# A change to a kernel

A Trainium2 kernel in raw Bass. Each change is traced through the code before it is run; then its result is given, and at the end why.

## The inputs

From the reference program:

~~~python
kernel_name = 'mk_metaformer_d2_conv_nchw2048_r4_3d731f'
~~~

The reference program's inputs, by name, type and shape:

~~~text
x: float32 [16, 512, 24, 12]
L0_conv_pe_W: float32 [512, 192]
L0_conv_pe_b: float32 [192]
L0_conv_ln_g: float32 [192]
L0_conv_ln_b: float32 [192]
L0_conv_in_W: float32 [192, 768]
L0_conv_conv_w: float32 [384, 1, 3]
L0_conv_conv_b: float32 [384]
L0_conv_xproj_W: float32 [384, 80]
L0_conv_dt_W: float32 [48, 384]
L0_conv_dt_b: float32 [384]
L0_conv_A_log: float32 [384, 16]
L0_conv_D_param: float32 [384]
L0_conv_out_W: float32 [384, 512]
L0_ffn_gate_up_proj: float32 [4, 512, 1024]
L0_ffn_down_proj: float32 [4, 512, 512]
L1_conv_pe_W: float32 [512, 192]
L1_conv_pe_b: float32 [192]
L1_conv_ln_g: float32 [192]
L1_conv_ln_b: float32 [192]
L1_conv_in_W: float32 [192, 768]
L1_conv_conv_w: float32 [384, 1, 3]
L1_conv_conv_b: float32 [384]
L1_conv_xproj_W: float32 [384, 80]
L1_conv_dt_W: float32 [48, 384]
L1_conv_dt_b: float32 [384]
L1_conv_A_log: float32 [384, 16]
L1_conv_D_param: float32 [384]
L1_conv_out_W: float32 [384, 512]
L1_ffn_router_gate: float32 [8, 512]
L1_ffn_expert_gate_up: float32 [8, 512, 512]
L1_ffn_expert_down: float32 [8, 256, 512]
~~~

## The kernel

This version passes the check below. Parts that the changes do not touch are left out, as marked.

~~~python
from contextlib import ExitStack
import concourse.bass as bass
import numpy as np
from concourse import mybir
P = 128
B, CH, H, W = 16, 512, 24, 12
S = H * W
T = B * S
KC = CH // P
HID, INNER, NS, RANK = 192, 384, 16, 48
HH = HID // 2
JC = INNER // P
L = 9
NT = B * L
TT = NT // 2
IB = B // 2
ROWT = S // 3
NROW = T // ROWT
XG = 8
GR = 6
NG = NROW // GR
XR = 3 * GR
TILES = T // P
E0, I0 = 4, 512
E1, I1 = 8, 256
CN = 288
NC = T // E0 // CN
EJ = TILES // E0
PIECE = 1024
PE0 = KC * (2 * I0 + CH) // PIECE
PE1 = (KC * 2 * I1 + 2 * CH) // PIECE
NP0, NP1 = E0 * PE0, E1 * PE1
MT = 2 * TILES + E1
ZT = 4
XSR = 4
GRING = 4
TB = (6, 7, 0)
def metaformer(nc, x, c_mat, c_ind, c_up, c_rout, pe_W, vec_hid, in_W, vec_inner, a_log, xproj, dt_W, out_W,
               w_ffn, router, out):
    f32, f32r, i32 = mybir.dt.float32, mybir.dt.float32r, mybir.dt.int32
    ALU, ACT, AX = mybir.AluOpType, mybir.ActivationFunctionType, mybir.AxisListType
    ds = bass.ds
    bc_dram = nc.dram_tensor("bc_dram", (2, 2 * NS, NT), f32, kind="Internal").ap()
    stat_dram = nc.dram_tensor("stat_dram", (2, E0, EJ * P), f32, kind="Internal").ap()
    xs_dram = nc.dram_tensor("xs_dram", (MT * P, CH), f32, kind="Internal").ap()
    y_dram = nc.dram_tensor("y_dram", (MT * P, CH), f32, kind="Internal").ap()
    ctx = ExitStack()
    with ctx:
        def sb(name, shape, dt=f32, life=ctx):
            return life.enter_context(nc.sbuf_tensor("sb_" + name, shape, dt))
        def sem(name):
            return ctx.enter_context(nc.semaphore(name))
        X = sb("X", [P, KC, T])
        mats = sb("mats", [P, 3, P])
        ident, ones, triu = mats[:, 0, :], mats[:, 1, :], mats[:, 2, :]
        eps = sb("eps", [P, 2])
        zero = sb("zero", [P, P])
        raw = sb("raw", [P, 2, PIECE])
        MV = sb("MV", [P, NROW, 2])
        ST6 = sb("ST6", [P, 2, GR, 6])
        SD = sb("SD", [P, NROW])
        RS = sb("RS", [P, NROW])
        PS = ctx.enter_context(nc.psum_tensor("ps", [P, 8, 512], f32))
        mix = ExitStack()
        before = nc.sbuf_bytes_remaining
        score = sb("score", [P, 2, TILES], f32, mix)
        pos = sb("pos", [P, 2, TILES], i32, mix)
        tile_expert = sb("tile_expert", [P, MT], i32, mix)
        tile_end = sb("tile_end", [P, E1], i32, mix)
        kept = before - nc.sbuf_bytes_remaining
        tables = ExitStack()
        R = {n: sb("R_" + n, [P, TILES, E1], f32, tables)
             for n in ("log", "e", "p", "oh1", "oh2", "t", "O", "pe")}
        q36 = {n: sb("q_" + n, [P, TILES], f32, tables) for n in ("mx", "sm", "rs", "m1", "m2", "k", "den", "pf")}
        scT = {n: sb("s_" + n, [P, E1, TILES], f32, tables) for n in ("tot", "inc", "exc", "cmp")}
        tables_end = nc.sbuf_bytes_remaining
        tables.close()
        gH = sb("gH", [TT, 2, CH], f32r, mix)
        gL = sb("gL", [TT, 2, CH], f32r, mix)
        upM = sb("upM", [TT, IB, S], f32r, mix)
        assert nc.sbuf_bytes_remaining <= tables_end
        MR = sb("MR", [P, 2 * TILES], f32, mix)
        statT = sb("statT", [2 * TILES, P], f32, mix)
        rw = sb("rw", [P, KC, E1], f32, mix)
        wbar = sb("wbar", [P, E1], f32, mix)
        body = ExitStack()
        mterm = sb("mterm", [P, NT], f32, body)
        pT = sb("pT", [P, KC, NT], f32, body)
        peW = sb("peW", [P, KC, HID], f32, body)
        vhid = sb("vhid", [TT, 3, HID], f32, body)
        inW = sb("inW", [HH, 2, 2 * INNER], f32, body)
        vinn = sb("vinn", [P, JC, 6], f32, body)
        alog = sb("alog", [P, JC, NS], f32, body)
        xpW = sb("xpW", [P, JC, RANK + 2 * NS], f32, body)
        dtW = sb("dtW", [RANK, INNER], f32, body)
        outW = sb("outW", [P, JC, CH], f32, body)
        tk = sb("tk", [TT, 2, HID], f32, body)
        mvh = sb("mvh", [TT, 2, 2], f32, body)
        sth = sb("sth", [TT, 2, 6], f32, body)
# ... lines 100 to 116 left out
        RI = sb("RI", [ROWT, NROW, 3], f32, patch)
        RM = sb("RM", [ROWT, NROW, 3], f32, patch)
        upS = sb("upS", [TT, IB, S], f32, patch)
        patch.close()
        scan_at = nc.sbuf_bytes_remaining
        db = sb("db", [P, 2, NS, NT], f32, body)
        hs = sb("hs", [P, NS, NT], f32, body)
        Bb = sb("Bb", [P, 2 * NS, NT], f32, body)
        a1 = sb("a1", [P, 2, NS, NT], f32, body)
        body.close()
        moe_in = ExitStack()
        XN = sb("XN", [P, TILES, CH], f32, moe_in)
        rout = sb("rout", [P, E1 + TILES + MT + E1 * TILES], f32, moe_in)
        e8 = {n: sb("e_" + n, [P, E1], f32, moe_in) for n in ("nt", "end", "base")}
        tcmp = sb("tcmp", [P, MT, E1 - 1], f32, moe_in)
        texp = sb("texp", [P, MT], f32, moe_in)
        nmr = sb("nmr", [P, TILES], f32, moe_in)
        moe_in_end = nc.sbuf_bytes_remaining
        moe_in.close()
        mix.close()
        ffn0 = ExitStack()
        w0 = [None, sb("w0_1", [P, 2, PE0 * PIECE], f32r, ffn0)]
        rmb = sb("rmb", [P, 2, CN], f32, ffn0)
        xr = sb("xr", [P, KC, CN], f32, ffn0)
        sg = sb("sg", [P, 2, CN], f32, ffn0)
        sb("pad0", [P, (nc.sbuf_bytes_remaining - scan_at) // 4], f32, ffn0)
        w0[0] = sb("w0_0", [P, 2, PE0 * PIECE], f32r, ffn0)
        xnH = sb("xnH", [P, KC, CN], f32r, ffn0)
        xnL = sb("xnL", [P, KC, CN], f32r, ffn0)
        itH = sb("itH", [P, KC, CN], f32r, ffn0)
        itL = sb("itL", [P, KC, CN], f32r, ffn0)
        ffn0.close()
        ffn1 = ExitStack()
# ... lines 150 to 174 left out
        x_loaded = [sem(f"x_loaded_{g}") for g in range(XG)]
        mixw, upm = sem("mix_weights"), sem("up_matrix")
        tp_ready, xtok_ready = sem("tp_ready"), sem("xtok_ready")
        st_done, mv_done, sd_ready = sem("st_done"), sem("mv_done"), sem("sd_ready")
# ... lines 179 to 187 left out
        a1_zero, scanned = sem("a1_zero"), sem("scanned")
        y_ready, og_ready, gh_ready, g_ready = sem("y_ready"), sem("og_ready"), sem("gh_ready"), sem("g_ready")
        up_ready, up_added = sem("up_ready"), sem("up_added")
        lt_ready, lt_free, lst_done, lmv_done = sem("lt_ready"), sem("lt_free"), sem("lst_done"), sem("lmv_done")
        lsd_ready, mr_ready = sem("lsd_ready"), sem("mr_ready")
        mrT, statT_ready, stats_out = sem("mrT"), sem("statT_ready"), sem("stats_out")
        dve = sem("dve_step")
        raw_loaded, split_step = [sem(f"raw_loaded_{r}") for r in range(2)], sem("split_step")
        w0_ready = sem("w0_ready")
        rm_loaded, rm_free, xr_done = sem("rm_loaded"), sem("rm_free"), sem("xr_done")
        xn_ready = sem("xn_ready")
        gu_ready, gu_free, sg_ready, sg_free = sem("gu_ready"), sem("gu_free"), sem("sg_ready"), sem("sg_free")
        it_step, it_ready = sem("it_step"), sem("it_ready")
        dn_ready, dn_free = sem("dn_ready"), sem("dn_free")
        wb_ready, wb_sb, rw_ready = sem("wb_ready"), sem("wb_sb"), sem("rw_ready")
        logit_ready, r_e, r_O, r_pre, r_tot = (sem("logit_ready"), sem("router_exp"), sem("router_onehot"),
                                               sem("router_prefix"), sem("router_totals"))
        routed, rexp_in, xnorm, nmr_ready = sem("routed"), sem("rexp_in"), sem("xnorm"), sem("nmr_ready")
        scattered = sem("scattered")
        w1_ready, slot_free = sem("w1_ready"), sem("slot_free")
        xs_loaded = [sem(f"xs_loaded_{r}") for r in range(XSR)]
        t_ready, xt_hi, xt_ready = sem("t_ready"), sem("xt_hi"), sem("xt_ready")
        g_up, sgt_ready, h_ready = sem("g_up"), sem("sgt_ready"), sem("h_ready")
        th_ready, ht_hi, ht_ready = sem("th_ready"), sem("ht_hi"), sem("ht_ready")
        d_ready, y_out, y_stored = sem("d_ready"), sem("y_out"), [sem("y_stored_0"), sem("y_stored_1")]
        g_loaded = [sem(f"g_loaded_{r}") for r in range(GRING)]
        gs_ready, gt_ready = sem("gs_ready"), sem("gt_ready")
        f_ready, f_added, stored = sem("f_ready"), sem("f_added"), sem("stored")
        def behind(engine, signal, i):
            if not isinstance(i, int) or i >= 2:
                engine.wait_ge(signal, i - 1)
        def images_before(tokens):
            return -(-tokens // S)
        block = ctx.enter_context(nc.Block())
        @block.sync
        def _(sp):
            sp.dma_start(mats[:, :, :], c_mat).then_inc(consts, 16)
            def load_mix_weights(l):
                for dst, src in ((ind[:, :], c_ind), (peW[:, :, :], pe_W[l]), (inW[:, :, :], in_W[l]),
                                 (vinn[:, :, :], vec_inner[l]), (alog[:, :, :], a_log[l]),
                                 (xpW[:, :, :], xproj[l]), (dtW[:, :], dt_W[l]), (outW[:, :, :], out_W[l])):
                    sp.dma_start(dst, src).then_inc(mixw, 16)
                sp.dma_start(vhid[:, :, :], vec_hid[l:l + 1].broadcast_to((TT, 3, HID))).then_inc(mixw, 16)
                sp.dma_start(upS[:, :, :], c_up).then_inc(mixw, 16)
            def exchange(l):
                sp.wait_ge(bc_ready, l + 1)
                sp.dma_start(bc_dram[l], bc[:, :]).then_inc(bc_out, 16)
                sp.wait_ge(bc_out, l * 16 + 16)
                sp.wait_ge(p_ready, l * 2 + 2)
                sp.dma_start(Bb[:, :, :], bc_dram[l:l + 1].broadcast_to((P, 2 * NS, NT))).then_inc(bc_in, 16)
            for b in range(B):
                if b == 2:
# ... lines 240 to 244 left out
            zrow = xs_dram.rearrange("(m p z) c -> m p (z c)", z=ZT, p=P)
            with sp.Fori(0, MT // ZT) as m:
                sp.dma_start(zrow[ds(m, 1)].rearrange("m p (a c) -> p (m a) c", c=P),
                             zero[:, :].unsqueeze(1).broadcast_to((P, ZT * CH // P, P))).then_inc(filled, 16)
            sp.wait_ge(statT_ready, 1)
            sp.dma_start(stat_dram.rearrange("a e (j t) -> (a e j) t", t=P), statT[:, :]).then_inc(stats_out, 16)
            sp.wait_ge(stats_out, 16)
            with sp.Fori(0, E0) as e:
                for c in range(NC):
                    sp.wait_ge(rm_free, e * NC + c + 1)
                    sp.dma_start(rmb[:, :, :],
                                 stat_dram[:, ds(e, 1), c * CN:(c + 1) * CN].rearrange("a e n -> e a n")
                                 .broadcast_to((P, 2, CN))).then_inc(rm_loaded, 16)
            sp.wait_ge(dn_free, E0 * NC + 1)
            load_mix_weights(1)
            sp.dma_start(rw[:, :, :], router).then_inc(upm, 16)
            exchange(1)
            sp.wait_ge(up_added, 2 * B + 2 * B)
            sp.wait_ge(g_ready, 2 + 2)
            sp.dma_start(rout[:, :], c_rout).then_inc(upm, 16)
            sp.wait_ge(scattered, 16 * 2 * TILES)
            xs_t = xs_dram.rearrange("(m p) c -> m p c", p=P)
            y_t = y_dram.rearrange("(m p) c -> m p c", p=P)
            def load(i, r):
                if not isinstance(i, int):
                    sp.wait_ge(t_ready, i - (XSR - 1))
                sp.dma_start(xs[:, r:r + 1, :], xs_t[i:i + 1].rearrange("m p c -> p m c") if isinstance(i, int)
                             else xs_t[ds(i, 1)].rearrange("m p c -> p m c")).then_inc(xs_loaded[r], 16)
            def store(i, r):
                sp.wait_ge(y_out, i + 1)
                sp.dma_start(y_t[ds(i, 1)].rearrange("m p c -> p m c"), ysb[:, r:r + 1, :]).then_inc(y_stored[r], 16)
            for i in range(XSR):
                load(i, i)
# ... lines 278 to 289 left out
        def _(pool):
            def split(p, dst_h, dst_l):
                r = p % 2
                pool.wait_ge(raw_loaded[r], 16 * (p // 2 + 1))
                pool.tensor_copy(dst_h, raw[:, r, :]).then_inc(split_step, 1)
                pool.wait_ge(split_step, 2 * p + 1)
                pool.tensor_tensor(dst_l, raw[:, r, :], dst_h.bitcast(f32), ALU.subtract).then_inc(split_step, 1)
                pool.wait_ge(split_step, 2 * p + 2)
                if p + 2 < NP0 + NP1:
                    pool.dma_start(raw[:, r, :], w_ffn[p + 2]).then_inc(raw_loaded[r], 16)
            def scan_inputs(l):
                pool.wait_ge(du_ready, l + 1)
                pool.wait_ge(bc_in, l * 16 + 16)
                for j in range(JC):
                    if j >= 2:
                        pool.wait_ge(scanned, l * JC + j - 1)
                    pool.tensor_tensor(db[:, j % 2, :, :], du[:, j:j + 1, :].broadcast_to((P, NS, NT)),
                                       Bb[:, 0:NS, :], ALU.mult).then_inc(db_ready, 1)
            pool.dma_start(raw[:, 0, :], w_ffn[0]).then_inc(raw_loaded[0], 16)
            pool.dma_start(raw[:, 1, :], w_ffn[1]).then_inc(raw_loaded[1], 16)
            scan_inputs(0)
            pool.wait_ge(y_ready, 1)
            for e in range(E0):
                if e == 1:
# ... lines 314 to 321 left out
            def split_expert(e):
                for q in range(PE1):
                    split(NP0 + e * PE1 + q, *(w1[:, 1 - e % 2, a, 2 * q:2 * q + 2, :].rearrange("p k n -> p (k n)")
                                               for a in range(2)))
                pool.sem_inc(w1_ready, 1)
            pool.wait_ge(y_ready, 2)
            split_expert(0)
            pool.wait_ge(routed, 2)
            pool.wait_ge(filled, 16 * (MT // ZT))
            for t in range(TILES):
                pool.wait_ge(xnorm, t + 1)
                for k in range(2):
                    pool.indirect_dma_start(
                        xs_dram, bass.IndirectOffsetOnAxis(ap=pos[:, k, t:t + 1], axis=0), XN[:, t, :], None)\
                        .then_inc(scattered, 16)
            pool.wait_ge(scattered, 16 * 2 * TILES)
# ... lines 338 to 353 left out
        def _(pe):
            def pool_patches(l, g):
                pe.wait_ge(ri_ready, l * 2 * NG + 2 * (g + 1))
                for t in range(g * GR, (g + 1) * GR):
                    for k in range(KC):
                        pe.matmul(PS[:, 4 + k // 2, (k % 2) * NT + 3 * t:(k % 2) * NT + 3 * t + 3],
                                  xtok[:, t % XR, k * P:(k + 1) * P], RI[:, t, :], start=True, stop=True)
                pe.matmul(PS[:, 3, 3 * g * GR:3 * (g + 1) * GR], ones[0:ROWT, :],
                          RM[:, g * GR:(g + 1) * GR, :].rearrange("p t a -> p (t a)"), start=True, stop=True)\
                    .then_inc(pooled, 1)
# ... lines 364 to 381 left out
            def mixer(l):
                pe.wait_ge(mixw, l * 160 + 160)
                pe.wait_ge(p_ready, l * 2 + 2)
                for tt in range(2):
                    for k in range(KC):
                        last = pe.matmul(PS[0:TT, tt, 0:HID], pT[:, k, tt * TT:(tt + 1) * TT], peW[:, k, :],
                                         start=k == 0, stop=k == KC - 1)
                last.then_inc(tok_ready, 1)
                pe.wait_ge(tk_ready, l + 1)
                for tt in range(2):
                    for h in range(2):
                        last = pe.transpose(PS[0:HH, 2, h * NT + tt * TT:h * NT + (tt + 1) * TT],
                                            tk[:, tt, h * HH:(h + 1) * HH], ident[0:TT, 0:TT])
                last.then_inc(tkT, 1)
                pe.wait_ge(tT_ready, l + 1)
                pe.wait_ge(mterm_ready, l + 1)
                pe.wait_ge(p_ready, l * 2 + 2)
                for m in range(2 * JC):
                    for h in range(2):
                        last = pe.matmul(PS[:, 3 + m // JC, (m % JC) * NT:(m % JC + 1) * NT],
                                         inW[:, h, m * P:(m + 1) * P], tT[:, h, :], start=h == 0, stop=h == 1)
                    if m % JC == JC - 1:
                        last.then_inc(xz_ready, 1)
                pe.wait_ge(u_ready, l + 1)
                for j in range(JC):
                    last = pe.matmul(PS[0:2 * NS, 5, 0:NT], xpW[:, j, RANK:], uu[:, j, :],
                                     start=j == 0, stop=j == JC - 1)
                last.then_inc(dbc_ready, 1)
                for j in range(JC):
                    last = pe.matmul(PS[0:RANK, 6, 0:NT], xpW[:, j, 0:RANK], uu[:, j, :],
                                     start=j == 0, stop=j == JC - 1)
                last.then_inc(dbc_ready, 1)
                pe.wait_ge(dl_ready, l + 1)
                for j in range(JC):
                    last = pe.matmul(PS[:, 7, j * NT:(j + 1) * NT], dtW[:, j * P:(j + 1) * P], dl[:, :],
                                     start=True, stop=True)
                last.then_inc(dt_ready, 1)
                for j in range(JC):
                    pe.wait_ge(hc_ready, l * JC + j + 1)
                    for n in range(NS):
                        last = pe.matmul(PS[:, 2, j * NT:(j + 1) * NT], ident, a1[:, j % 2, n, :],
                                         start=n == 0, stop=n == NS - 1)
                    last.then_inc(ysum, 1)
                pe.wait_ge(y_ready, l + 1)
                for tt in range(2):
                    for j in range(JC):
                        last = pe.matmul(PS[0:TT, tt, :], yy[:, j, tt * TT:(tt + 1) * TT], outW[:, j, :],
                                         start=j == 0, stop=j == JC - 1)
                last.then_inc(og_ready, 1)
            def upsample(l, b):
                for half in range(2):
                    if b:
                        pe.wait_ge(up_added, l * 2 * B + 2 * (b - 1) + half + 1)
                    for k in (2 * half, 2 * half + 1):
                        for g, first in ((gH, True), (gL, False)):
                            last = pe.matmul(PS[:, 2 + k, 0:S], g[:, b // IB, k * P:(k + 1) * P],
                                             upM[:, b % IB, :], start=first, stop=not first)
                    last.then_inc(up_ready, 1)
            def tile_transposes(l, q, view):
                if q >= len(TB):
                    pe.wait_ge(lt_free, l * TILES + q - len(TB) + 1)
                for k in range(KC):
                    last = pe.transpose(PS[:, TB[q % len(TB)], k * P:(k + 1) * P], view(k), ident)
                last.then_inc(lt_ready, 1)
            pe.wait_ge(consts, 16)
            patches(0)
# ... lines 448 to 450 left out
            for b in range(B):
                upsample(0, b)
                while q < TILES and images_before(E0 * P * (q // E0 + 1)) <= b:
                    pe.wait_ge(up_added, 2 * images_before(E0 * P * (q // E0 + 1)))
                    tile_transposes(0, q, lambda k: Xe[:, k, q % E0, (q // E0) * P:(q // E0 + 1) * P])
                    q += 1
            while q < TILES:
                pe.wait_ge(up_added, 2 * images_before(E0 * P * (q // E0 + 1)))
                tile_transposes(0, q, lambda k: Xe[:, k, q % E0, (q // E0) * P:(q // E0 + 1) * P])
                q += 1
            pe.wait_ge(mr_ready, 2)
            pe.transpose(PS[0:2 * TILES, 2, 0:P], MR[:, :], ident).then_inc(mrT, 1)
            def three(out_ap, wl, wh, xl, xh, start, stop):
                pe.matmul(out_ap, wh, xh, start=start, stop=False)
                pe.matmul(out_ap, wl, xh, start=False, stop=False)
                return pe.matmul(out_ap, wh, xl, start=False, stop=stop)
            pe.wait_ge(statT_ready, 1)
            with pe.Fori(0, E0 // 2) as ee:
# ... lines 469 to 487 left out
                                last = three(PS[:, 4 + h, 0:CN], w0[s][:, 1, o:o + P], w0[s][:, 0, o:o + P],
                                             itL[:, k, :], itH[:, k, :], k == 0, k == KC - 1)
                        last.then_inc(dn_ready, 1)
            patches(1)
            mixer(1)
            pe.wait_ge(upm, 16)
            pe.wait_ge(gh_ready, 1 + 1)
            pe.wait_ge(g_ready, 2 + 2)
            for k in range(KC):
                last = pe.matmul(PS[:, 1, 0:E1], ones, rw[:, k, :], start=k == 0, stop=k == KC - 1)
            last.then_inc(wb_ready, 1)
            pe.wait_ge(rw_ready, 1)
            pe.wait_ge(g_ready, 2 + 2)
            def router_tile(t):
                pe.wait_ge(up_added, 2 * B + 2 * images_before(P * (t + 1)))
                tile_transposes(1, t, lambda k: X[:, k, t * P:(t + 1) * P])
                for k in range(KC):
                    last = pe.matmul(PS[:, 1, t * E1:(t + 1) * E1], X[:, k, t * P:(t + 1) * P], rw[:, k, :],
                                     start=k == 0, stop=k == KC - 1)
                return last
            t = 0
            for b in range(B):
                upsample(1, b)
                while t < TILES and images_before(P * (t + 1)) <= b:
                    router_tile(t)
                    t += 1
            while t < TILES:
                last = router_tile(t)
                t += 1
            last.then_inc(logit_ready, 1)
            pe.wait_ge(r_O, 1)
            O = R["O"][:, :, :].rearrange("p t e -> p (t e)")
            pe.matmul(PS[:, 2, 0:TILES * E1], triu, O, start=True, stop=True).then_inc(r_pre, 1)
            pe.matmul(PS[:, 3, 0:TILES * E1], ones, O, start=True, stop=True).then_inc(r_pre, 1)
            pe.wait_ge(routed, 2)
            def transposes(i, turn, r, s):
                pe.wait_ge(xs_loaded[r], 16 * turn + 16)
                behind(pe, xt_ready, i)
                for k in range(KC):
                    last = pe.transpose(PS[:, s, k * P:(k + 1) * P], xs[:, r, k * P:(k + 1) * P], ident)
                last.then_inc(t_ready, 1)
            def slot_of(i):
                e = pe.value_load(tile_expert[0:1, i:i + 1] if isinstance(i, int) else tile_expert[0:1, ds(i, 1)],
                                  min_val=0, max_val=E1 - 1)
                return e, (e + 1) % 2
            def gate_up(i, s, slot, ks):
                for k in ks:
                    wh = w1[:, ds(slot, 1), 0, k, :]
                    wl = w1[:, ds(slot, 1), 1, k, :]
                    pe.matmul(PS[:, 2 + s, :], xtH[:, s, k, :], wh, start=k == 0, stop=False)
                    pe.matmul(PS[:, 2 + s, :], xtL[:, s, k, :], wh, start=False, stop=False)
                    last = pe.matmul(PS[:, 2 + s, :], xtH[:, s, k, :], wl, start=False, stop=k == KC - 1)
                return last
            def hidden_transposes(i, s):
                pe.wait_ge(h_ready, i + 1)
                behind(pe, ht_ready, i)
                for k in range(2):
                    last = pe.transpose(PS[:, 4 + s, k * P:(k + 1) * P], hh[:, s, k * P:(k + 1) * P], ident)
                last.then_inc(th_ready, 1)
            def down(i, s, slot):
                pe.wait_ge(ht_ready, i + 1)
                behind(pe, y_out, i)
                for k in range(2):
                    wh = w1[:, ds(slot, 1), 0, KC + k, :]
                    wl = w1[:, ds(slot, 1), 1, KC + k, :]
                    pe.matmul(PS[:, 6 + s, :], htH[:, s, k, :], wh, start=k == 0, stop=False)
                    pe.matmul(PS[:, 6 + s, :], htL[:, s, k, :], wh, start=False, stop=False)
                    last = pe.matmul(PS[:, 6 + s, :], htH[:, s, k, :], wl, start=False, stop=k == 1)
                last.then_inc(d_ready, 1)
# ... lines 557 to 570 left out
            transposes(0, 0, 0, 0)
            step(0, 0, 1, 0, first=True)
            for i in (1, 2, 3):
                step(i, i % 2, (i + 1) % XSR, (i + 1) // XSR)
# ... lines 575 to 581 left out
            for t in range(TILES):
# ... lines 583 to 585 left out
                for k in range(KC):
                    last = pe.transpose(PS[:, t % 4, k * P:(k + 1) * P], gt[:, t % 2, k * P:(k + 1) * P], ident)
                last.then_inc(f_ready, 1)
        @block.scalar
        def _(act):
            def patch_sd(l, g):
                act.wait_ge(mv_done, l * NROW + GR * (g + 1))
                act.activation(SD[0:ROWT, g * GR:(g + 1) * GR], MV[0:ROWT, g * GR:(g + 1) * GR, 1], ACT.Sqrt,
                               bias=eps[0:ROWT, 0:1]).then_inc(sd_ready, 1)
            def patches(l):
                for g in range(NG):
                    for t in range(g * GR, (g + 1) * GR):
                        act.wait_ge(tp_ready, l * NROW + t + 1)
                        if t >= XR and t % GR == 0:
                            act.wait_ge(pooled, l * NG + g - 2)
                        act.activation(xtok[:, t % XR, :], PS[0:ROWT, t % 3, :], ACT.Copy).then_inc(xtok_ready, 1)
                    if g:
                        patch_sd(l, g - 1)
                patch_sd(l, NG - 1)
                act.wait_ge(pooled, l * NG + NG)
                act.activation(mterm[:, :], PS[:, 3, 0:NT], ACT.Copy).then_inc(mterm_ready, 1)
            def mixer(l):
                act.wait_ge(var_h, l * 2 + 2)
                act.activation(sdh[:, :], mvh[:, :, 1], ACT.Sqrt, bias=eps[0:TT, 1:2]).then_inc(sd_h, 1)
                act.wait_ge(tkT, l + 1)
                act.activation(tT[:, :, :], PS[0:HH, 2, 0:2 * NT].rearrange("p (h t) -> p h t", h=2), ACT.Copy)\
                    .then_inc(tT_ready, 1)
                act.wait_ge(acc_ready, l + 1)
                act.activation(uu[:, :, :], acc[:, :, :], ACT.Silu).then_inc(u_ready, 1)
                act.wait_ge(xz_ready, l * 2 + 2)
                act.activation(sz[:, :, :], PS[:, 4, 0:JC * NT].rearrange("p (j t) -> p j t", j=JC), ACT.Silu)\
                    .then_inc(z_ready, 1)
                act.wait_ge(mixw, l * 160 + 160)
                act.activation(negA[:, :, :], alog[:, :, :], ACT.Exp).then_inc(ea_ready, 1)
                act.wait_ge(ab_ready, l + 1)
                act.activation(ab[:, :, :], ab[:, :, :], ACT.Exp, scale=-1.0).then_inc(ex_done, 1)
                act.wait_ge(ex_done, l * 2 + 1)
                act.activation(ab[:, :, :], ab[:, :, :], ACT.Ln, bias=1.0).then_inc(ex_done, 1)
                act.wait_ge(na_ready, l + 1)
                act.wait_ge(sp_ready, l + 1)
                act.wait_ge(a1_zero, l + 1)
                for j in range(JC):
                    if j >= 2:
                        act.wait_ge(ysum, l * JC + j - 1)
                    for n in range(NS):
                        last = act.activation(a1[:, j % 2, n, :].rearrange("p (b t) -> p b t", t=L)[:, :, 1:],
                                              delta[:, j, :].rearrange("p (b t) -> p b t", t=L)[:, :, 1:],
                                              ACT.Identity, scale=negA[:, j, n:n + 1], bias=1.0)
                    last.then_inc(a1_ready, 1)
                act.wait_ge(og_ready, l + 1)
                act.activation(gH[:, :, :], PS[0:TT, 0:2, :], ACT.Copy).then_inc(gh_ready, 1)
            patches(0)
            mixer(0)
            act.wait_ge(lmv_done, TILES)
            act.activation(SD[:, 0:TILES], MV[:, 0:TILES, 1], ACT.Sqrt, bias=eps[:, 1:2]).then_inc(lsd_ready, 1)
            act.wait_ge(mrT, 1)
            act.activation(statT[:, :], PS[0:2 * TILES, 2, 0:P], ACT.Copy).then_inc(statT_ready, 1)
            act.wait_ge(statT_ready, 1)
            act.wait_ge(stats_out, 16)
            with act.Fori(0, E0 * NC) as n:
                for m in range(KC):
                    act.wait_ge(gu_ready, n * KC + m + 1)
                    act.wait_ge(sg_free, n * KC + m + 1)
                    act.activation(sg[:, m % 2, :], PS[:, 2 * (m % 2), 0:CN], ACT.Silu).then_inc(sg_ready, 1)
            patches(1)
            mixer(1)
            act.wait_ge(wb_ready, 1)
            act.activation(wbar[:, :], PS[:, 1, 0:E1], ACT.Copy, scale=1.0 / CH).then_inc(wb_sb, 1)
            act.wait_ge(g_ready, 2 + 2)
            for t in range(TILES):
                act.wait_ge(lt_ready, TILES + t + 1)
                act.activation(XN[:, t, :], PS[:, TB[t % len(TB)], :], ACT.Copy).then_inc(lt_free, 1)
            act.wait_ge(lmv_done, TILES + TILES)
            act.activation(SD[:, 0:TILES], MV[:, 0:TILES, 1], ACT.Sqrt, bias=eps[:, 1:2]).then_inc(lsd_ready, 1)
            act.wait_ge(rexp_in, 1)
            act.activation(R["e"][:, :, :], R["t"][:, :, :], ACT.Exp).then_inc(r_e, 1)
            act.wait_ge(r_pre, 2)
            act.activation(scT["tot"][:, :, :], PS[:, 3, 0:TILES * E1].rearrange("p (t e) -> p e t", e=E1), ACT.Copy)\
                .then_inc(r_tot, 1)
            act.wait_ge(nmr_ready, 1)
            for t in range(TILES):
                act.activation(XN[:, t, :], XN[:, t, :], ACT.Identity, scale=RS[:, t:t + 1], bias=nmr[:, t:t + 1])\
                    .then_inc(xnorm, 1)
            def x_hi(i, s):
                act.wait_ge(t_ready, i + 1)
                behind(act, g_up, i)
                act.activation(xtH[:, s, :, :], PS[:, s, :].rearrange("p (k n) -> p k n", n=P), ACT.Copy)\
                    .then_inc(xt_hi, 1)
            def silu(i, s):
                act.wait_ge(g_up, i + 1)
                behind(act, h_ready, i)
                act.activation(sgt[:, s, :], PS[:, 2 + s, 0:512:2], ACT.Silu).then_inc(sgt_ready, 1)
            def h_hi(i, s):
                act.wait_ge(th_ready, i + 1)
                behind(act, d_ready, i)
                act.activation(htH[:, s, :, :], PS[:, 4 + s, 0:2 * P].rearrange("p (k n) -> p k n", n=P), ACT.Copy)\
                    .then_inc(ht_hi, 1)
            def y_copy(i, s, turn):
                act.wait_ge(d_ready, i + 1)
                if turn is not None:
                    act.wait_ge(y_stored[s], turn * 16)
                act.activation(ysb[:, s, :], PS[:, 6 + s, :], ACT.Copy).then_inc(y_out, 1)
            def step(i, s, turn, first=False, last=False):
                if not last:
                    x_hi(i + 1, 1 - s)
                if not first:
                    h_hi(i - 1, 1 - s)
                silu(i, s)
                if not first:
                    y_copy(i - 1, 1 - s, turn)
            act.wait_ge(scattered, 16 * 2 * TILES)
            x_hi(0, 0)
            step(0, 0, None, first=True)
            step(1, 1, None)
            step(2, 0, None)
# ... lines 701 to 704 left out
            step(MT - 2, 0, MT // 2 - 2)
            step(MT - 1, 1, MT // 2 - 1, last=True)
            h_hi(MT - 1, 1)
            y_copy(MT - 1, 1, MT // 2 - 1)
            for t in range(TILES):
                act.wait_ge(g_loaded[t % GRING], 32 * (t // GRING + 1))
                if t >= 2:
                    act.wait_ge(gt_ready, t - 1)
                act.activation(gs[:, t % 2, :], g1[:, t % GRING, :], ACT.Copy, scale=score[:, 0, t:t + 1])\
                    .then_inc(gs_ready, 1)
        @block.vector
        def _(v):
            steps = [0]
            def link(ins):
                steps[0] += 1
                ins.then_inc(dve, 1)
                v.wait_ge(dve, steps[0])
            def count(ins):
                steps[0] += 1
                return ins.then_inc(dve, 1)
            link(v.memset(zero[:, :], 0.0))
            link(v.memset(eps[:, 0:1], 1e-6))
            link(v.memset(eps[:, 1:2], 1e-5))
            def patch_weights(l, g):
                sl = slice(g * GR, (g + 1) * GR)
                v.wait_ge(mv_done, l * NROW + (g + 1) * GR)
                v.wait_ge(sd_ready, l * NG + g + 1)
                link(v.reciprocal(RS[0:ROWT, sl], SD[0:ROWT, sl]))
                ins = v.tensor_tensor(RI[:, sl, :], RS[0:ROWT, sl].unsqueeze(2).broadcast_to((ROWT, GR, 3)),
                                      ind[:, :].unsqueeze(1).broadcast_to((ROWT, GR, 3)), ALU.mult)
                ins.then_inc(ri_ready, 1)
                v.wait_ge(ri_ready, l * 2 * NG + 2 * g + 1)
                v.tensor_tensor(RM[:, sl, :], RI[:, sl, :],
                                MV[0:ROWT, sl, 0].unsqueeze(2).broadcast_to((ROWT, GR, 3)), ALU.mult)\
                    .then_inc(ri_ready, 1)
# ... lines 740 to 758 left out
            def mixer(l):
# ... lines 760 to 809 left out
                for j in range(JC):
# ... lines 811 to 817 left out
                    v.tensor_tensor_scan(flat(hs[:, :, :]), flat(a1[:, j % 2, :, :]), flat(db[:, j % 2, :, :]), 0.0,
                                         ALU.mult, ALU.add).then_inc(scanned, 1)
                    v.wait_ge(scanned, l * JC + j + 1)
                    v.tensor_tensor(a1[:, j % 2, :, :], hs[:, :, :], Bb[:, NS:, :], ALU.mult).then_inc(hc_ready, 1)
# ... lines 822 to 826 left out
                v.wait_ge(z_ready, l + 1)
                v.tensor_tensor(yy[:, :, :], yy[:, :, :], sz[:, :, :], ALU.mult).then_inc(y_ready, 1)
                v.wait_ge(gh_ready, l + 1)
                v.tensor_tensor(gL[:, :, :], PS[0:TT, 0:2, :], gH[:, :, :].bitcast(f32), ALU.subtract)\
                    .then_inc(g_ready, 1)
                v.wait_ge(g_ready, l * 2 + 2)
            def add_upsampled(l, b):
                for half in range(2):
                    v.wait_ge(up_ready, l * 2 * B + 2 * b + half + 1)
                    dst = X[:, 2 * half:2 * half + 2, b * S:(b + 1) * S]
                    v.tensor_tensor(dst, dst, PS[:, 2 + 2 * half:4 + 2 * half, 0:S], ALU.add).then_inc(up_added, 1)
            def token_stats(l, q, src, at, read):
                v.bn_stats(ST6[:, (q // GR) % 2, q % GR, :], src).then_inc(read, 1)
                if q % GR == GR - 1:
                    v.wait_ge(read, q + 1)
                    for i in range(q + 1 - GR, q + 1):
                        v.bn_aggr(MV[:, at(i), :], ST6[:, (i // GR) % 2, i % GR, :]).then_inc(lmv_done, 1)
            def first_stats(q):
                v.wait_ge(lt_ready, q + 1)
                token_stats(0, q, PS[:, TB[q % len(TB)], :], lambda i: (i % E0) * EJ + i // E0, lt_free)
            patches(0)
            mixer(0)
# ... lines 849 to 865 left out
            def normalise(n, r):
                v.wait_ge(rm_loaded, n * 16 + 16)
                e, c = n // NC, n % NC
                src = Xe[:, :, ds(e, 1), ds(c * CN, CN)].rearrange("p k e n -> p k (e n)") \
                    if not isinstance(n, int) else Xe[:, :, e, c * CN:(c + 1) * CN]
                v.tensor_tensor(xr[:, :, :], src, rmb[:, 0:1, :].broadcast_to((P, KC, CN)), ALU.mult)\
                    .then_inc(xr_done, 1)
                v.wait_ge(xr_done, n * 2 + 1)
                v.tensor_tensor(xr[:, :, :], xr[:, :, :], rmb[:, 1:2, :].broadcast_to((P, KC, CN)), ALU.subtract)\
                    .then_inc(xr_done, 1)
                v.wait_ge(xr_done, n * 2 + 2)
# ... lines 877 to 880 left out
                v.wait_ge(it_step, n * (2 * KC + 1) + 1)
                v.tensor_tensor(xnL[:, :, :], xr[:, :, :], xnH[:, :, :].bitcast(f32), ALU.subtract)\
                    .then_inc(xn_ready, 1)
                v.wait_ge(xn_ready, n + 1)
            def chunk(n, r, last=False):
                e, c = n // NC, n % NC
                for m in range(KC):
# ... lines 888 to 892 left out
                    v.wait_ge(it_step, n * (2 * KC + 1) + (2 * m + 2))
                    v.tensor_tensor(itL[:, m, :], sg[:, m % 2, :], itH[:, m, :].bitcast(f32), ALU.subtract)\
                        .then_inc(it_step, 1)
                    v.wait_ge(it_step, n * (2 * KC + 1) + (2 * m + 3))
# ... lines 897 to 900 left out
                v.wait_ge(dn_ready, n + 1)
                dst = Xe[:, :, ds(e, 1), ds(c * CN, CN)].rearrange("p k e n -> p k (e n)") \
                    if not isinstance(n, int) else Xe[:, :, e, c * CN:(c + 1) * CN]
                v.tensor_tensor(dst, dst, PS[:, 4:8, 0:CN], ALU.add).then_inc(dn_free, 1)
            normalise(0, 0)
            with v.Fori(0, E0 * NC // 2 - 1) as nn:
                for r in range(2):
                    chunk(nn * 2 + r, r)
            chunk(E0 * NC - 2, 0)
            chunk(E0 * NC - 1, 1, last=True)
            v.wait_ge(dn_free, E0 * NC + 1)
            patches(1)
            mixer(1)
            v.wait_ge(wb_sb, 1)
            v.wait_ge(upm, 16)
            v.tensor_tensor(rw[:, :, :], rw[:, :, :], wbar[:, :].unsqueeze(1).broadcast_to((P, KC, E1)), ALU.subtract)\
                .then_inc(rw_ready, 1)
            t = 0
            for b in range(B):
                add_upsampled(1, b)
                while t < TILES and images_before(P * (t + 1)) <= b:
                    v.wait_ge(lt_free, TILES + t + 1)
                    token_stats(1, t, XN[:, t, :], lambda i: i, lst_done)
                    t += 1
            while t < TILES:
                v.wait_ge(lt_free, TILES + t + 1)
                token_stats(1, t, XN[:, t, :], lambda i: i, lst_done)
                t += 1
            v.wait_ge(lmv_done, 2 * TILES)
            v.wait_ge(lsd_ready, 2)
            link(v.reciprocal(RS[:, 0:TILES], SD[:, 0:TILES]))
            v.scalar_tensor_tensor(nmr[:, :], MV[:, 0:TILES, 0], -1.0, RS[:, 0:TILES], ALU.mult, ALU.mult)\
                .then_inc(nmr_ready, 1)
            full = (P, TILES, E1)
            by_tile = lambda ap: ap.unsqueeze(2).broadcast_to(full)
            by_expert = lambda ap: ap.unsqueeze(1).broadcast_to(full)
            A = {n: ap[:, :, :] for n, ap in R.items()}
            Q = {n: ap[:, :] for n, ap in q36.items()}
            v.wait_ge(logit_ready, 1)
            v.wait_ge(upm, 32)
            link(v.tensor_tensor(A["log"], PS[:, 1, 0:TILES * E1].rearrange("p (t e) -> p t e", e=E1),
                                 by_tile(RS[:, 0:TILES]), ALU.mult))
            link(v.tensor_reduce(Q["mx"], A["log"], AX.X, ALU.max))
            v.tensor_tensor(A["t"], A["log"], by_tile(Q["mx"]), ALU.subtract).then_inc(rexp_in, 1)
            v.wait_ge(r_e, 1)
            link(v.tensor_reduce(Q["sm"], A["e"], AX.X, ALU.add))
            link(v.reciprocal(Q["rs"], Q["sm"]))
            link(v.tensor_tensor(A["p"], A["e"], by_tile(Q["rs"]), ALU.mult))
            def best(m, onehot):
                link(v.tensor_reduce(m, A["p"], AX.X, ALU.max))
                link(v.tensor_tensor(A["t"], A["p"], by_tile(m), ALU.is_equal))
                link(v.tensor_tensor(A["t"], A["t"], by_expert(w8), ALU.mult))
                link(v.tensor_reduce(Q["k"], A["t"], AX.X, ALU.max))
                link(v.tensor_tensor(onehot, by_expert(w8), by_tile(Q["k"]), ALU.is_equal))
            best(Q["m1"], A["oh1"])
            link(v.scalar_tensor_tensor(A["p"], A["oh1"], -2.0, A["p"], ALU.mult, ALU.add))
            best(Q["m2"], A["oh2"])
            v.tensor_tensor(A["O"], A["oh1"], A["oh2"], ALU.add).then_inc(r_O, 1)
            link(v.tensor_tensor(Q["den"], Q["m1"], Q["m2"], ALU.add))
            link(v.reciprocal(Q["den"], Q["den"]))
            link(v.tensor_tensor(score[:, 0, :], Q["m1"], Q["den"], ALU.mult))
            link(v.tensor_tensor(score[:, 1, :], Q["m2"], Q["den"], ALU.mult))
            v.wait_ge(r_tot, 1)
            tot, inc, exc, cmp = (scT[n][:, :, :] for n in ("tot", "inc", "exc", "cmp"))
            nt, end, base = (e8[n][:, :] for n in ("nt", "end", "base"))
            flat = lambda ap: ap.rearrange("p e t -> p (e t)")
            link(v.tensor_tensor_scan(flat(inc), jmask, flat(tot), 0.0, ALU.mult, ALU.add))
            link(v.tensor_tensor(exc, inc, tot, ALU.subtract))
            link(v.tensor_tensor(cmp, inc[:, :, TILES - 1:TILES].broadcast_to((P, E1, TILES)),
                                 j128.unsqueeze(1).broadcast_to((P, E1, TILES)), ALU.is_gt))
            link(v.tensor_reduce(nt, cmp, AX.X, ALU.add))
            link(v.tensor_tensor_scan(end, one8, nt, 0.0, ALU.mult, ALU.add))
            link(v.tensor_tensor(base, end, nt, ALU.subtract))
            link(v.tensor_scalar(base, base, float(P), None, ALU.mult))
            link(v.tensor_scalar(tile_end[:, :], end, 1.0, None, ALU.max))
            link(v.tensor_tensor(tcmp[:, :, :], end[:, 0:E1 - 1].unsqueeze(1).broadcast_to((P, MT, E1 - 1)),
                                 iMT.unsqueeze(2).broadcast_to((P, MT, E1 - 1)), ALU.is_le))
            link(v.tensor_reduce(texp[:, :], tcmp[:, :, :], AX.X, ALU.add))
            link(v.tensor_copy(tile_expert[:, :], texp[:, :]))
            v.wait_ge(r_pre, 2)
            link(v.tensor_tensor(A["pe"], PS[:, 2, 0:TILES * E1].rearrange("p (t e) -> p t e", e=E1),
                                 exc.rearrange("p e t -> p t e"), ALU.add))
            link(v.tensor_tensor(A["pe"], A["pe"], by_expert(base), ALU.add))
            for k, oh in enumerate(("oh1", "oh2")):
                link(v.tensor_tensor(A["t"], A["pe"], A[oh], ALU.mult))
                link(v.tensor_reduce(Q["pf"], A["t"], AX.X, ALU.add))
                link(v.tensor_copy(pos[:, k, :], Q["pf"]))
                v.sem_inc(routed, 1)
            def x_lo(i, s):
                v.wait_ge(xt_hi, i + 1)
                v.tensor_tensor(xtL[:, s, :, :], PS[:, s, :].rearrange("p (k n) -> p k n", n=P),
                                xtH[:, s, :, :].bitcast(f32), ALU.subtract).then_inc(xt_ready, 1)
            def hidden(i, s):
                v.wait_ge(sgt_ready, i + 1)
                behind(v, th_ready, i)
                v.tensor_tensor(hh[:, s, :], sgt[:, s, :], PS[:, 2 + s, 1:512:2], ALU.mult).then_inc(h_ready, 1)
            def h_lo(i, s):
                v.wait_ge(ht_hi, i + 1)
                v.tensor_tensor(htL[:, s, :, :], PS[:, 4 + s, 0:2 * P].rearrange("p (k n) -> p k n", n=P),
                                htH[:, s, :, :].bitcast(f32), ALU.subtract).then_inc(ht_ready, 1)
            def step(i, s, first=False, last=False):
                if not last:
                    x_lo(i + 1, 1 - s)
                if not first:
                    h_lo(i - 1, 1 - s)
                hidden(i, s)
            v.wait_ge(scattered, 16 * 2 * TILES)
            x_lo(0, 0)
            step(0, 0, first=True)
            step(1, 1)
            with v.Fori(1, MT // 2 - 1) as g:
                for s in range(2):
                    step(g * 2 + s, s)
            step(MT - 2, 0)
            step(MT - 1, 1, last=True)
            h_lo(MT - 1, 1)
            def add_out(t):
                v.wait_ge(f_ready, t + 1)
                dst = X[:, :, t * P:(t + 1) * P]
                v.tensor_tensor(dst, dst, PS[:, t % 4, :].rearrange("p (k n) -> p k n", n=P), ALU.add)\
                    .then_inc(f_added, 1)
            for t in range(TILES):
# ... lines 1023 to 1025 left out
                v.scalar_tensor_tensor(gt[:, t % 2, :], g2[:, t % GRING, :], score[:, 1, t:t + 1], gs[:, t % 2, :],
                                       ALU.mult, ALU.add).then_inc(gt_ready, 1)
                if t:
                    add_out(t - 1)
            add_out(TILES - 1)
def bilinear():
    def axis(n):
        at = np.maximum((np.arange(n, dtype=np.float32) + np.float32(0.5)) * np.float32(3 / n) - np.float32(0.5), 0)
        i0 = np.minimum(np.floor(at).astype(np.int32), 2)
        i1 = np.minimum(i0 + 1, 2)
        w = at - i0.astype(np.float32)
        m = np.zeros((3, n), np.float32)
        for o in range(n):
            m[i0[o], o] += 1 - w[o]
            m[i1[o], o] += w[o]
        return m
    return np.einsum("ay,bx->abyx", axis(H), axis(W)).reshape(L, S)
def constants():
    mats = np.stack([np.eye(P), np.ones((P, P)), np.triu(np.ones((P, P)), 1)], 1).astype(np.float32)
    token = np.arange(ROWT)
    ind = (((token % W) // (W // 3))[:, None] == np.arange(3)).astype(np.float32) / (H // 3 * W // 3)
    up = np.zeros((IB, L, IB, S), np.float32)
    for b in range(IB):
        up[b, :, b] = bilinear()
    mask = np.ones((E1, TILES), np.float32)
    mask[:, 0] = 0
    row = np.concatenate([E1 - np.arange(E1), P * np.arange(TILES), np.arange(MT), mask.ravel()]).astype(np.float32)
    return {"c_mat": mats, "c_ind": ind, "c_up": up.reshape(TT, IB, S), "c_rout": np.tile(row, (P, 1))}
def kernel(**inputs):
    import concourse.bacc as bacc
    from concourse.bass_utils import run_bass_kernel_spmd
    def both(name):
        return [np.asarray(inputs[f"L{l}_conv_{name}"]) for l in range(2)]
    def rows(a, n):
        return a.reshape(n, a.shape[0] // n, *a.shape[1:]).swapaxes(0, 1)
# ... lines 1061 to 1074 left out
    def pieces(a, n):
        e, r, c = a.shape
        return a.reshape(e, n, r // (n * P), P, c).swapaxes(2, 3).reshape(e, n, P, PIECE)
# ... lines 1078 to 1083 left out
    for name, a in arrays.items():
        a = np.ascontiguousarray(a)
        data[f"in_{name}"] = a
        args.append(nc.dram_tensor(f"in_{name}", a.shape, mybir.dt.from_np(a.dtype), kind="ExternalInput").ap())
    args.append(nc.dram_tensor("out_x", (B, CH, S), mybir.dt.float32, kind="ExternalOutput").ap())
# ... lines 1089 to 1092 left out
~~~

## The check

Each version is built for the chip and then run in the instruction-level simulator with its race detector on. The run must end, and the outputs must be finite and agree with the reference within bounds. A version can fail by a data race, a semaphore race, a deadlock, NaN or inf, wrong values, a read of memory that it has not written, or a refusal by the build. The simulator fills memory that was never written with NaN and refuses most reads of bytes that still belong to an earlier tile.

## Change 1, to the kernel above

~~~diff
--- before.py
+++ after.py
@@ -35,6 +35,8 @@
 XSR = 4
 GRING = 4
 TB = (6, 7, 0)
+RB = (6, 0)
+RC = 256
 def metaformer(nc, x, c_mat, c_ind, c_up, c_rout, pe_W, vec_hid, in_W, vec_inner, a_log, xproj, dt_W, out_W,
                w_ffn, router, out):
     f32, f32r, i32 = mybir.dt.float32, mybir.dt.float32r, mybir.dt.int32
@@ -81,7 +83,6 @@
         assert nc.sbuf_bytes_remaining <= tables_end
         MR = sb("MR", [P, 2 * TILES], f32, mix)
         statT = sb("statT", [2 * TILES, P], f32, mix)
-        rw = sb("rw", [P, KC, E1], f32, mix)
         wbar = sb("wbar", [P, E1], f32, mix)
         body = ExitStack()
         mterm = sb("mterm", [P, NT], f32, body)
@@ -131,6 +132,9 @@
         tcmp = sb("tcmp", [P, MT, E1 - 1], f32, moe_in)
         texp = sb("texp", [P, MT], f32, moe_in)
         nmr = sb("nmr", [P, TILES], f32, moe_in)
+        eyeR = sb("eyeR", [P, KC, P + E1], f32, moe_in)
+        rw = eyeR[:, :, P:]
+        logits = sb("logits", [P, TILES, E1], f32, moe_in)
         moe_in_end = nc.sbuf_bytes_remaining
         moe_in.close()
         mix.close()
@@ -200,7 +204,7 @@
         it_step, it_ready = sem("it_step"), sem("it_ready")
         dn_ready, dn_free = sem("dn_ready"), sem("dn_free")
         wb_ready, wb_sb, rw_ready = sem("wb_ready"), sem("wb_sb"), sem("rw_ready")
-        logit_ready, r_e, r_O, r_pre, r_tot = (sem("logit_ready"), sem("router_exp"), sem("router_onehot"),
+        logits_ready, r_e, r_O, r_pre, r_tot = (sem("logits_ready"), sem("router_exp"), sem("router_onehot"),
                                                sem("router_prefix"), sem("router_totals"))
         routed, rexp_in, xnorm, nmr_ready = sem("routed"), sem("rexp_in"), sem("xnorm"), sem("nmr_ready")
         scattered = sem("scattered")
@@ -216,6 +220,8 @@
         def behind(engine, signal, i):
             if not isinstance(i, int) or i >= 2:
                 engine.wait_ge(signal, i - 1)
+        def router_banks(t):
+            return PS[:, RB[t % 2]:RB[t % 2] + 2, :].rearrange("p b (h n) -> p (b h) n", n=RC)
         def images_before(tokens):
             return -(-tokens // S)
         block = ctx.enter_context(nc.Block())
@@ -257,8 +263,9 @@
                                  .broadcast_to((P, 2, CN))).then_inc(rm_loaded, 16)
             sp.wait_ge(dn_free, E0 * NC + 1)
             load_mix_weights(1)
-            sp.dma_start(rw[:, :, :], router).then_inc(upm, 16)
             exchange(1)
+            sp.wait_ge(y_ready, 2)
+            sp.dma_start(rw, router).then_inc(upm, 16)
             sp.wait_ge(up_added, 2 * B + 2 * B)
             sp.wait_ge(g_ready, 2 + 2)
             sp.dma_start(rout[:, :], c_rout).then_inc(upm, 16)
@@ -500,11 +507,13 @@
             pe.wait_ge(g_ready, 2 + 2)
             def router_tile(t):
                 pe.wait_ge(up_added, 2 * B + 2 * images_before(P * (t + 1)))
-                tile_transposes(1, t, lambda k: X[:, k, t * P:(t + 1) * P])
+                if t >= 2:
+                    pe.wait_ge(logits_ready, t - 1)
                 for k in range(KC):
-                    last = pe.matmul(PS[:, 1, t * E1:(t + 1) * E1], X[:, k, t * P:(t + 1) * P], rw[:, k, :],
-                                     start=k == 0, stop=k == KC - 1)
-                return last
+                    at = k % 2 * RC
+                    last = pe.matmul(PS[:, RB[t % 2] + k // 2, at:at + P + E1], X[:, k, t * P:(t + 1) * P],
+                                     eyeR[:, k, :], start=True, stop=True)
+                last.then_inc(lt_ready, 1)
             t = 0
             for b in range(B):
                 upsample(1, b)
@@ -512,9 +521,8 @@
                     router_tile(t)
                     t += 1
             while t < TILES:
-                last = router_tile(t)
+                router_tile(t)
                 t += 1
-            last.then_inc(logit_ready, 1)
             pe.wait_ge(r_O, 1)
             O = R["O"][:, :, :].rearrange("p t e -> p (t e)")
             pe.matmul(PS[:, 2, 0:TILES * E1], triu, O, start=True, stop=True).then_inc(r_pre, 1)
@@ -654,7 +662,8 @@
             act.wait_ge(g_ready, 2 + 2)
             for t in range(TILES):
                 act.wait_ge(lt_ready, TILES + t + 1)
-                act.activation(XN[:, t, :], PS[:, TB[t % len(TB)], :], ACT.Copy).then_inc(lt_free, 1)
+                act.activation(XN[:, t, :].rearrange("p (k n) -> p k n", n=P), router_banks(t)[:, :, 0:P], ACT.Copy)\
+                    .then_inc(lt_free, 1)
             act.wait_ge(lmv_done, TILES + TILES)
             act.activation(SD[:, 0:TILES], MV[:, 0:TILES, 1], ACT.Sqrt, bias=eps[:, 1:2]).then_inc(lsd_ready, 1)
             act.wait_ge(rexp_in, 1)
@@ -913,18 +922,22 @@
             mixer(1)
             v.wait_ge(wb_sb, 1)
             v.wait_ge(upm, 16)
-            v.tensor_tensor(rw[:, :, :], rw[:, :, :], wbar[:, :].unsqueeze(1).broadcast_to((P, KC, E1)), ALU.subtract)\
+            link(v.tensor_copy(eyeR[:, :, 0:P], ident.unsqueeze(1).broadcast_to((P, KC, P))))
+            v.tensor_tensor(rw, rw, wbar[:, :].unsqueeze(1).broadcast_to((P, KC, E1)), ALU.subtract)\
                 .then_inc(rw_ready, 1)
+            def router_tile(t):
+                v.wait_ge(lt_free, TILES + t + 1)
+                v.tensor_reduce(logits[:, t, :], router_banks(t)[:, :, P:P + E1].rearrange("p k e -> p e k"), AX.X,
+                                ALU.add).then_inc(logits_ready, 1)
+                token_stats(1, t, XN[:, t, :], lambda i: i, lst_done)
             t = 0
             for b in range(B):
                 add_upsampled(1, b)
                 while t < TILES and images_before(P * (t + 1)) <= b:
-                    v.wait_ge(lt_free, TILES + t + 1)
-                    token_stats(1, t, XN[:, t, :], lambda i: i, lst_done)
+                    router_tile(t)
                     t += 1
             while t < TILES:
-                v.wait_ge(lt_free, TILES + t + 1)
-                token_stats(1, t, XN[:, t, :], lambda i: i, lst_done)
+                router_tile(t)
                 t += 1
             v.wait_ge(lmv_done, 2 * TILES)
             v.wait_ge(lsd_ready, 2)
@@ -936,9 +949,9 @@
             by_expert = lambda ap: ap.unsqueeze(1).broadcast_to(full)
             A = {n: ap[:, :, :] for n, ap in R.items()}
             Q = {n: ap[:, :] for n, ap in q36.items()}
-            v.wait_ge(logit_ready, 1)
+            v.wait_ge(logits_ready, TILES)
             v.wait_ge(upm, 32)
-            link(v.tensor_tensor(A["log"], PS[:, 1, 0:TILES * E1].rearrange("p (t e) -> p t e", e=E1),
+            link(v.tensor_tensor(A["log"], logits[:, :, :],
                                  by_tile(RS[:, 0:TILES]), ALU.mult))
             link(v.tensor_reduce(Q["mx"], A["log"], AX.X, ALU.max))
             v.tensor_tensor(A["t"], A["log"], by_tile(Q["mx"]), ALU.subtract).then_inc(rexp_in, 1)
~~~

### Trace

1. Hunks in order.
 - `RB = (6, 0)` and `RC = 256` are added; `TB` stays for layer 0.
 - `rw` leaves the `mix` stack. `eyeR` [P, 4, 136], its view `rw = eyeR[:, :, P:]` and `logits` [P, 36, 8] join `moe_in`.
 - The semaphore `logit_ready` becomes `logits_ready`.
 - `router_banks(t)` views two PSUM banks as four runs of 256 words.
 - The sync engine loads `rw` after `exchange(1)` and a new `y_ready` wait.
 - PE `router_tile` loses the transposes and the bank-1 accumulation. It now multiplies by `eyeR` into banks 6,7 or 0,1.
 - `last.then_inc(logit_ready, 1)` goes.
 - ACT copies XN out of the new banks.
 - The vector engine builds the identity, adds a reduce per tile, and reads `logits` instead of PSUM.

2. Addresses. How much does each stack move? T = 4608, TILES = 36, MT = 80, NT = 144. `moe_in` before the new names: XN 73728, rout 412*4 = 1648, e8 96, tcmp 2240, texp 320, nmr 144, together 78176. `eyeR` takes 4*136*4 = 2176, offsets 78176 to 80352. `logits` takes 1152, up to 81504. `mix` shrinks by 128. The permanent part is about 85032 bytes, `mix` about 19168, so `moe_in` ends near 185704.

3. Does the expert weight buffer still fit above that? Its declaration is left out. Its uses (`w1[:, 1 - e % 2, a, 2 * q:2 * q + 2, :]`, three q, 512 columns) give 2*6*512*4 = 24576 per slot. If slot 1 starts at `moe_in_end`, it ends near 210280. The usable size in the Trainium skill's SBUF page is about 208 KiB = 212992. The old `ffn0` gives a second bound: w0_1 49152, rmb, xr and sg 9216, then w0_0 49152 and 18432 more, at least 85032 + 125952 = 210984. That layout already built, so 210280 fits, with a margin of about 2.7 KB. The declared layout itself is not printed.

4. `pad0` has size `(nc.sbuf_bytes_remaining - scan_at) // 4`, and `scan_at` now lies 128 bytes lower. Can it turn negative? The printed body tensors sum to 24904; those used in printed lines but declared in the gap (uu, acc, sz, ab, delta, du, yy at 1728 each, tT, dl, bc and others) add about 14.6 KB. `scan_at` then lies near 143.7 KB against 143400 for the end of `sg`. A few hundred bytes remain, on an estimate.

5. What lay under `eyeR` when the DMA writes `rw`? The lines are `sp.wait_ge(y_ready, 2)` then `sp.dma_start(rw, router)`. The scan group is db 18432, hs 9216, Bb 18432, a1 18432 = 64512. It must end within about 208 KiB, so it starts at body offset at most about 44280 and at least 24904. Offsets 78176 to 81504 lie inside it on any such value, so yy and outW, which PE still reads after `y_ready`, are not touched.

6. Are the scan group's accesses finished at `y_ready` 2? Pool reads Bb for db and signals `db_ready`; the scan consumes db. The vector engine's `hc_ready` multiply is the last reader of Bb and hs. PE waits `hc_ready`, sums a1, and signals `ysum`. The lines between that and `yy * sz` are left out, but yy is made from that sum. The multiply carrying `y_ready` comes after all of these, so the DMA is ordered behind them. The patch buffer that shares the bytes (upS) was already overlaid by Bb before this point.

7. Can the new wait on the sync engine block? `exchange(1)` is issued before it, so Bb is delivered and the scan can run. `y_ready` 2 needs mixer(1), which needs `load_mix_weights(1)`, issued earlier. PE's `pe.wait_ge(upm, 16)` comes after its mixer(1), so no cycle. Could `upm` 16 be met by rout instead? rout is issued after `up_added` 64, which needs `rw_ready`, which needs the vector engine past `upm` 16. Only rw can meet it.

8. Who writes all of `eyeR` before PE reads it? Columns 128 to 135 come by DMA. `link(v.tensor_copy(eyeR[:, :, 0:P], ident...))` writes 0 to 127 and waits its own completion. The subtract on `rw` follows and signals `rw_ready`; PE holds `pe.wait_ge(rw_ready, 1)`. PE's wbar matmul reads `rw` earlier, and the subtract is behind `wb_sb`, which follows that matmul. The identity copy touches other columns.

9. Matmul arithmetic. `lhsT = X[:, k, tile]` is [channels, tokens], `eyeR[:, k, :]` is [channels, 136], output [tokens, 136]. Columns 0:128 are the transposed block, 128:136 the partial logits of block k. Places: k=0 bank b at 0, k=1 bank b at 256 to 392, k=2 and 3 in bank b+1. All are inside 512 words. Each has `start=True`. The Trainium skill's PSUM page says a start clears written bits of the whole bank and not data; no later matmul accumulates here, so the cleared bits do no harm.

10. View: `PS[:, RB[t % 2]:RB[t % 2] + 2, :]` merges bank step 512 and half step 256 into four rows of 256. ACT copies [P, 4, 128] into XN viewed the same way. The reduce reads [P, 8, 4] and sums over k into [P, 8], in f32. PSUM is legal for both engines. Logits were a sum over the same 512 products, now in four partial sums, so only rounding differs.

11. Bank reuse. Tile 0 writes 6,7 and tile 1 writes 0,1. Tile 2 waits `logits_ready` 1, tile 35 waits 34, which covers tiles 0 to 33. The reduce of tile t waits `lt_free` 36+t+1, so ACT's copy of those banks has finished too. ACT and the vector engine never share a bank at once: the reduce follows the copy, while ACT's next tile uses the other pair.

12. First use of the banks: bank 1 held the wbar product, read by ACT before `wb_sb`, before `rw_ready`. Banks 0,1 held the og product, read before `g_ready` 4. Banks 6,7 held the dl and dt inputs, consumed before y. Upsample uses 2 to 5, disjoint.

13. Does the loop interleaving hang? PE at image b issues upsample(b), then its tiles; the vector engine at b adds image b, then reduces the same tiles. t=0: images_before(128) = 1, both at b=1. Tiles 0 and 1 (256 tokens) come at b=1; tile 2 (384 tokens) at b=2 needs logits of tile 0, issued at b=1. At the end tile 35 needs 16 images, so both run it in the trailing loop after all adds. PE's upsample(b) needs only the previous image's add. ACT waits `lt_ready` alone. No cycle.

14. Later consumers: `v.wait_ge(logits_ready, TILES)` waits 36 reduces, exactly 36 increments. R tables overlay gH, gL and upM; the last `up_ready` wait shows PE has read those. `logits` and `eyeR` are overlaid by later weights only after routing and `scattered`.

15. Forecast. No fault was found. The riskiest new access is the early DMA into `rw` over the scan buffers, closed by `sp.wait_ge(y_ready, 2)`. What remains is the unprinted allocation of the second expert stage and `pad0`. The change is expected to pass.

Verdict before the run: it passes the check (chance of passing: 86 in 100).

### Result

The version passed the check.

## Why change 1 passed

A near version failed with a data race:

~~~text
PsumBankConflict: PSUM bank conflict (core 0): Activation READ(ps) and the earlier DVE READ(ps) both use PSUM bank 6, partitions 0-31, and nothing orders them: the earlier instruction is DVE instruction #718 and engine Activation is only synchronized with DVE instructions through #715.
Prior Instruction I-7207 : DVE TensorReduce wait:S[lt_ready]>=37 out=[dt.float32@sb_logits_set:[[288, 128], [1, 8]]] in=[dt.float32@ps_set+3200:[[4096, 128], [1, 8], [256, 4]]] op=AluOpType.add axis=AxisListType.X  update:S[logits_ready]++1
[cut]
~~~

From that version to this one:

~~~diff
--- before.py
+++ after.py
@@ -509,5 +509,4 @@
                 pe.wait_ge(up_added, 2 * B + 2 * images_before(P * (t + 1)))
                 if t >= 2:
-                    pe.wait_ge(lt_free, TILES + t - 1)
                     pe.wait_ge(logits_ready, t - 1)
                 for k in range(KC):
@@ -928,8 +927,7 @@
                 .then_inc(rw_ready, 1)
             def router_tile(t):
-                v.wait_ge(lt_ready, TILES + t + 1)
+                v.wait_ge(lt_free, TILES + t + 1)
                 v.tensor_reduce(logits[:, t, :], router_banks(t)[:, :, P:P + E1].rearrange("p k e -> p e k"), AX.X,
                                 ALU.add).then_inc(logits_ready, 1)
-                v.wait_ge(lt_free, TILES + t + 1)
                 token_stats(1, t, XN[:, t, :], lambda i: i, lst_done)
             t = 0
~~~

The easiest break is the pair of PSUM banks that two engines read for each tile. ACT copies `router_banks(t)[:, :, 0:P]` into `XN`, and the vector engine reduces columns `P:P + E1` of the same banks. The columns are disjoint, but the message and the Trainium skill's PSUM page both judge by bank and partition quadrant, two reads included.

The line that keeps it right is `v.wait_ge(lt_free, TILES + t + 1)` before the reduce: ACT's copy increments `lt_free`, so the reduce starts after it.

The near version waited there on `lt_ready`, which PE raises for both readers at once, and took `lt_free` only after the reduce. Its message shows `S[lt_ready]>=37`, which is tile 0, and `ps_set+3200`, which is bank 6 (6 * 512 = 3072) plus 128. The Activation side is cut; it is likely tile 0's copy, because PE writes tile 2 only after `logits_ready` 1.

With the order copy, then reduce, `pe.wait_ge(logits_ready, t - 1)` covers both readers. PE's own `lt_free` wait could therefore go. On the chip the skill page reports such colliding reads as an error with wrong data; the near version there is not run.

The trace in hindsight. The forecast was right, and step 11 decided it: "the reduce follows the copy", with PE's `logits_ready` wait guarding reuse of the pair.

Step 4 is false in "`scan_at` now lies 128 bytes lower": `scan_at = nc.sbuf_bytes_remaining` is a remaining count and rises by 128. It is the address of the scan buffers that falls; the doubt about `pad0` is the same.

Steps 3 and 4 rested on unprinted allocations. The pass settles that the build finds room and that `pad0` is legal. Step 7's "Only rw can meet it" and step 6's chain to `y_ready` also crossed left-out lines; the run reported no race there.

The sums 78176, 81504, 185704, 64512 and 44280 recount correctly.

To carry over. When a change makes two engines read different columns of one PSUM bank, check that one reader waits for the other's completion, not only for the matmul that filled the bank. Then check that the writer's reuse wait covers the last reader of that chain.
